# A change to a kernel

A Trainium2 kernel in raw Bass. Each change is traced through the code before it is run; then its result is given, and at the end why.

## The inputs

The reference program's inputs, by name, type and shape:

~~~text
x: float32 [8, 256, 128]
ctx_1024: float32 [8, 256, 128]
L0_attn_W_dkv: float32 [128, 32]
L0_attn_W_uk: float32 [32, 512]
L0_attn_W_uv: float32 [32, 512]
L0_attn_W_dq: float32 [128, 64]
L0_attn_W_uq: float32 [64, 512]
L0_attn_W_qr: float32 [64, 256]
L0_attn_W_kr: float32 [128, 32]
L0_attn_W_out: float32 [512, 128]
L0_attn_idx_wq: float32 [128, 256]
L0_attn_idx_wk: float32 [128, 64]
L0_attn_idx_w: float32 [4]
L0_attn_raw_delta: float32 [16]
L0_ffn_gate_w: float32 [8, 128]
L0_ffn_w1: float32 [8, 128, 512]
L0_ffn_b1: float32 [8, 512]
L0_ffn_w2: float32 [8, 512, 128]
L0_ffn_b2: float32 [8, 128]
~~~

## The kernel

This version passes the check below. Parts that the changes do not touch are left out, as marked.

~~~python
from contextlib import ExitStack
import numpy as np
import concourse.bass as bass
from concourse import mybir
from concourse.mybir import EngineType
ALU = mybir.AluOpType
ACT = mybir.ActivationFunctionType
F32 = mybir.dt.float32
BF16 = mybir.dt.bfloat16
U32 = mybir.dt.uint32
F32R = mybir.dt.float32r
I32 = mybir.dt.int32
AX = mybir.AxisListType.X
NB, L, DM = 8, 256, 128
NH, CKV, DR, DH, CQ = 8, 32, 32, 64, 64
WIN, FAR = 64, 32
NIH = 4
RH, RD = 16, 8
NE, FF = 8, 512
# ... lines 20 to 24 left out
SCALE = (DH + DR) ** -0.5
EPS = 1e-5
TAKEN = -3.4e38
NS = 20
SCORES_AT = (5.5, 6, 7, 8, 9.5, 10.5, 11.5, 12.5)
LEAD_A, LEAD_C, LEAD_D = 2, 2, 4
# ... lines 31 to 47 left out
def plan():
    at, free = {}, [(step, s) for step in range(2, NB) for s in TILE_SLOTS] + [(NB, s) for s in END_SLOTS]
# ... lines 50 to 55 left out
    gather, first, second, third = {}, {}, {}, {}
    for n in range(DENSE):
        g = GROUP_OF[n]
        if g < ALONE:
            step, s = ends[g]
# ... lines 61 to 65 left out
def constants():
# ... lines 67 to 81 left out
    two = lambda a, b: np.stack([a, b], 3).reshape(128, -1)
# ... lines 83 to 94 left out
    scale = base[None, None, :] ** (t[..., None] / 512.0)
# ... lines 96 to 121 left out
class Sig:
    def __init__(self, sem, per, lead=0):
        self.sem, self.per, self.lead = sem, per, lead
    def at(self, n, k):
        return (n + self.lead) * self.per + k
class Own:
    def __init__(self, eng, sig):
        self.eng, self.sig, self.n, self.k = eng, sig, 0, 0
    def batch(self, s, n):
        self.n = n
        if s < 0:
            assert self.k in (0, self.sig.per), (self.sig.sem.name, self.k, self.sig.per)
            self.k = 0
    def did(self, ins):
        ins.then_inc(self.sig.sem, 1)
        self.k += 1
        return self.k
    def wait(self, k):
        self.eng.wait_ge(self.sig.sem, self.sig.at(self.n, k))
# ... lines 141 to 146 left out
        self.first, self.last = (isinstance(n, int) and n == k for k in (0, NB - 1))
# ... lines 148 to 152 left out
def build(nc, io, out):
    ctx = ExitStack()
    with ctx:
        sb = lambda name, shape, dt=F32: ctx.enter_context(nc.sbuf_tensor(name, shape, dt))
        pb = lambda name: ctx.enter_context(nc.psum_tensor(name, [128, 512], F32))
        def sig(name, per, lead=0):
            return Sig(ctx.enter_context(nc.semaphore(name)), per, lead)
        con = constants()
        cat, parts = {}, []
        at = 0
# ... lines 163 to 173 left out
        C = lambda name, rows=128: cst[0:rows, cat[name][0]:cat[name][1]]
# ... lines 175 to 180 left out
        wuqT = early_s[:, 576:832].rearrange("p (a c) -> p a c", c=CQ)
        wukvT = early_s[:, 832:1088].rearrange("p (a c) -> p a c", c=CKV)
        wout = early_s[:, 1088:1600].rearrange("p (a c) -> p a c", c=DM)
        wqr = early_s[0:CQ, 1600:1856]
# ... lines 185 to 187 left out
        absq = early_w[0:CQ, 1536:1792]
        wdq, wdqT = early_w[:, 1792:1856], early_w[0:CQ, 1856:1984]
        wq_all = sb("wq_all", [128, 512])
        wvo = sb("wvo", [64, 4, DM])
        dl = sb("dl", [128, 6, 17])
        rot_c, rot_s = sb("rot_c", [128, 3, 2, 32]), sb("rot_s", [128, 3, 2, 32])
        rank_t = sb("rank_t", [96, FAR])
        rank_u = sb("rank_u", [96, FAR])
# ... lines 196 to 204 left out
        qn = sb("qn", [128, 2, NH, 128])
        pa, pr = sb("pa", [128, 2, 256]), sb("pr", [128, 2, 256])
# ... lines 207 to 209 left out
        ktab = sb("ktab", [128, 2, 96])
        kdn = sb("kdn", [128, 2, 128])
        ktop, krest = sb("ktop", [128, 192]), sb("krest", [128, 192])
        kspl = sb("kspl", [128, 2, 2, 96], F32R)
        kstk = sb("kstk", [128, 2, 2, 96], F32R)
        high = sb("high", [128, 1], U32)
# ... lines 216 to 233 left out
        r1, r2, rkn = (sb(n, [128, 2, DM]) for n in ("r1", "r2", "rkn"))
# ... lines 235 to 244 left out
        before, ones = sb("before", [128, 128], BF16), sb("ones", [128, 128], BF16)
# ... lines 246 to 248 left out
        flag, upto, row0 = sb("flag", [128, most]), sb("upto", [128, most]), sb("row0", [128, NE])
# ... lines 250 to 260 left out
        bG, bS = pb("bG"), pb("bS")
        bM = pb("bM")
        TURNED, LATENT, WEIGHED = 0, 256, 384
        bW = [pb("bW0"), pb("bW1")]
        bC = pb("bC")
        bH = pb("bH")
        bR = pb("bR")
        d_weights, d_out_weights, d_delta, d_late, d_tables = (
            sig(n, 0) for n in ("d_weights", "d_out_weights", "d_delta", "d_late", "d_tables"))
# ... lines 270 to 274 left out
        w_full, w_free = sig("w_full", 7), sig("w_free", 7)
        s_prep = sig("s_prep", 14)
        s_rot, s_sin, s_dl = (sig(n, 1) for n in ("s_rot", "s_sin", "s_dl"))
        s_zero = sig("s_zero", 1)
        s_pass = sig("s_pass", 0)
        a_full = sig("a_full", 15, 2)
        a_free = sig("a_free", 15, 2)
# ... lines 282 to 287 stand in the diff
        g_kv, g_q = sig("g_kv", 1, 1), sig("g_q", 2, 1)
        g_spl, g_top = sig("g_spl", 5, 1), sig("g_top", 1, 1)
        o_ready = sig("o_ready", 6, 2)
        g_full = sig("g_full", 12, 2)
# ... lines 292 to 331 left out
        def first_bank(g, t):
            return bH if g < ALONE else (bH, bG)[t % 2]
        def program(stage_a, stage_b, stage_c, stage_d, tile_list, tile, collect, summed, means, normed, dense, dense_end):
            listed = {GROUPS[g][0][-1] + 2: g for g in range(len(GROUPS))}
            for step in range(-2, NB + 1):
                def batch(k):
                    n = step + k
                    return Inst(n, n % 2, n // 2) if 0 <= n < NB else None
                for s in range(NS):
                    def run(f, at_, k, lead, low=0):
                        for own, i in ((at_ + lead, batch(k)), (at_ + lead - NS, batch(k + 1))):
                            if i is not None and own >= low:
                                if own == low:
                                    f(low - 1, i)
                                f(own, i)
# ... lines 347 to 363 stand in the diff
                        tile(*TILE_AT[step, s + 0.5], 0)
                        tile(*TILE_AT[step, s + 0.5], 1)
                    if (step, s) in GATHER_AT:
                        collect(GATHER_AT[step, s])
                    if (step, s) in SUM_AT:
                        summed(SUM_AT[step, s])
                    if (step, s) in MEAN_AT:
                        means(MEAN_AT[step, s])
                    if (step, s) in NORM_AT:
                        normed(NORM_AT[step, s])
# ... lines 374 to 392 left out
        def _(sp):
            for s_ in d_put + d_out:
                sp.sem_inc(s_.sem, s_.per * s_.lead)
# ... lines 396 to 409 left out
            load(d_out_weights, OUT_WEIGHTS, (
                (wqr[:, :], io["W_qr"]), (wout[:, :, :], io["W_out"].rearrange("(c p) n -> p c n", p=128)),
            ))
            sp.dma_start(xn[:, 0, :, :], io["x"][0].rearrange("(t p) d -> p t d", p=128)).then_inc(d_x[0].sem, 16)
            load(d_late, LATE, (
# ... lines 415 to 417 left out
            load(d_tables, TABLES, (
                (cst[:, at_[1]:], con_dram[:, at_[1]:]),
                (idxw[:, :], io["idx_w"].rearrange("(o n) -> o n", o=1).broadcast_to([128, NIH])),
            ))
            def stage_a(s, i):
                if s == 2 and not i.last:
                    q = 1 - i.par
                    sp.wait_ge(a_full.sem, a_full.at(i.n - 1, 1))
                    sp.dma_start(xn[:, q, :, :], io["x"][i.n + 1].rearrange("(t p) d -> p t d", p=128)).then_inc(d_x[q].sem, 16)
                if s == 13:
                    row = slots_dram[i.par]
                    put = row[0:128 * FAR].rearrange("(p j) -> p j", j=FAR)
                    sp.wait_ge(a_slot.sem, a_slot.at(i.n, 2))
                    sp.dma_start(put, ja[:, :]).then_inc(d_put[i.par].sem, 16)
                    put = row[128 * FAR:].rearrange("(p j) -> p j", j=FAR)
                    sp.dma_start(put, jb[:, :]).then_inc(d_put[i.par].sem, 16)
                    sp.wait_ge(d_put[i.par].sem, d_put[i.par].at(i.half, 32))
                    sp.wait_ge(o_ready.sem, o_ready.at(i.n - 1, 6))
                    sp.dma_start(sidx[:, :], row.rearrange("(o n) -> o n", o=1).broadcast_to([128, (L - WIN) * FAR])).then_inc(d_idx[i.par].sem, 16)
            def stage_b(s, i):
                if s == 2:
# ... lines 439 to 445 stand in the diff
                            m = min(4, n - r)
                            sp.dma_start(xs_dram[g][128 * r:128 * (r + m), :].rearrange("(p r) d -> p (r d)", p=128),
                                         zt[:, 0:128 * m]).then_inc(d_clear.sem, 16)
            def stage_c(s, i):
# ... lines 450 to 510 left out
            program(stage_a, stage_b, stage_c, stage_d, tile_list, tile, collect, summed, means, normed, dense, dense_end)
# ... lines 512 to 514 left out
        def _(pool):
            for s_ in (own_ga, g_kv, g_q, g_spl, own_gc, r_k, r_q, r_v):
                pool.sem_inc(s_.sem, s_.per * s_.lead)
            nc.gpsimd.memset(kdn[:, :, 32:96], 0.0).then_inc(s_zero.sem, 1)
            nc.gpsimd.memset(cnm[:, :, :, :], 0.0).then_inc(s_zero.sem, 1)
# ... lines 520 to 526 stand in the diff
            hv = lambda ap: ap.rearrange("p (h a d) -> p h a d", a=2, d=16)
            def stage_a(s, i):
                oa.batch(s, i.n)
                if s == 6:
                    pool.wait_ge(a_soft.sem, a_soft.at(i.n, 3))
                    pool.wait_ge(a_full.sem, a_full.at(i.n - 1, 11))
                    pool.wait_ge(g_spl.sem, g_spl.at(i.n - 1, 5))
                    a = oa.did(TT(ktab[:, :, 32:64], kr[:, :, :], ka[:, :, :], ALU.add))
                    b = oa.did(TT(ktab[:, :, 64:80], kr[:, :, 16:32], ka[:, :, 16:32], ALU.add))
                    b = oa.did(TT(ktab[:, :, 80:96], kr[:, :, 0:16], ka[:, :, 0:16], ALU.add))
                    c = oa.did(nc.gpsimd.tensor_copy(kdn[:, :, 0:32], ktab[:, :, 0:32]))
                    oa.wait(b)
                    d = oa.did(TT(kg1[:, :, :], ktab[:, :, 32:64], rot_c[:, 2, :, :], ALU.mult))
                    e = oa.did(TT(kg2[:, :, :], ktab[:, :, 64:96], rot_s[:, 2, :, :], ALU.mult))
                    oa.wait(e)
# ... lines 542 to 547 stand in the diff
                    oa.wait(a)
                    n4 = hv(pr[:, t, :])
                    pool.wait_ge(g_q.sem, g_q.at(i.n, t))
                    for kind in range(2):
                        if kind == 1:
                            oa.wait(oa.k)
                        c4 = hv(rot_c[:, kind, t, :]).broadcast_to([128, NH, 2, 16])
                        s4 = hv(rot_s[:, kind, t, :]).broadcast_to([128, NH, 2, 16])
                        a = oa.did(TT(hv(g1[:, :]), n4, c4, ALU.mult))
                        for h in range(2):
                            b = oa.did(TT(hv(g2[:, :])[:, :, h, :], n4[:, :, 1 - h, :], s4[:, :, h, :], ALU.mult))
                        oa.wait(b)
                        u, v = (g[:, :].rearrange("p (h d) -> p h d", d=32) for g in (g1, g2))
                        if kind == 0:
                            oa.did(TT(qn[:, t, :, 32:64], u, v, ALU.add))
                            oa.did(TT(qn[:, t, :, 64:96], u, v, ALU.add))
                        else:
                            TT(qn[:, t, :, 96:128], u, v, ALU.add).then_inc(g_q.sem, 1)
                if s == 11:
                    pool.wait_ge(g_kv.sem, g_kv.at(i.n, 1))
                    pool.wait_ge(g_full.sem, g_full.at(i.n - 2, 12))
                    table = ktab[:, :, :].rearrange("p t c -> p (t c)")
                    pool.wait_ge(g_top.sem, g_top.at(i.n, 1))
                    TT(krest[:, :], table, ktop[:, :], ALU.subtract).then_inc(g_spl.sem, 1)
                    pool.wait_ge(g_spl.sem, g_spl.at(i.n, 1))
                    two = lambda ap: ap.rearrange("p (t c) -> p t c", t=2)
                    nc.gpsimd.tensor_copy(kspl[:, i.par, 0, :], ktop[:, 0:96]).then_inc(g_spl.sem, 1)
                    nc.gpsimd.tensor_copy(kspl[:, i.par, 1, :], krest[:, 0:96]).then_inc(g_spl.sem, 1)
                    pool.wait_ge(g_spl.sem, g_spl.at(i.n, 3))
                    nc.gpsimd.tensor_copy(kstk[0:64, i.par, :, :], two(ktop[0:64, :])).then_inc(g_spl.sem, 1)
                    pool.wait_ge(g_spl.sem, g_spl.at(i.n, 4))
                    nc.gpsimd.tensor_copy(kstk[64:128, i.par, :, :], two(krest[0:64, :])).then_inc(g_spl.sem, 1)
                    pool.wait_ge(g_spl.sem, g_spl.at(i.n, 5))
            def stage_b(s, i):
                pass
            def rotate(dst, src, cos, sin, t1, t2, done):
# ... lines 584 to 590 left out
                TT(dst, t1[:, :, :], t2[:, :, :], ALU.add).then_inc(done.sem, 1)
            def stage_c(s, i):
# ... lines 593 to 598 left out
                if s == 0:
                    pool.wait_ge(c_av.sem, c_av.at(i.n - 1, 2))
                    pool.sem_inc(s_pass.sem, 1)
                    heads = lambda ap: ap.rearrange("p t (g v e) -> p t g v e", v=4, e=RD)
                    for v in range(4):
                        nc.gpsimd.tensor_copy(heads(cnm[:, :, v, :])[:, :, :, v, :],
                                              heads(cn[:, i.par, :, :])[:, :, :, v, :]).then_inc(r_v.sem, 1)
# ... lines 606 to 638 left out
            def summed(n):
# ... lines 640 to 645 left out
                gates = v8[:, n, :, 0:2].rearrange("p t (r o) -> p r t o", o=1).broadcast_to([128, 2, 2, DM])
                os_.wait(os_.did(TT(rows, rows, gates, ALU.mult)))
                os_.wait(os_.did(TT(a, rows[:, 0, :, :], rows[:, 1, :, :], ALU.add)))
                TT(a, a, x2[:, n, :, :], ALU.add).then_inc(f_sum.sem, 1)
            def means(n):
                pass
            def normed(n):
                p = n % 2
                pool.wait_ge(f_root.sem, f_root.at(n, 1))
                for t in range(2):
                    nc.gpsimd.tensor_scalar(acc[:, p, t, :], acc[:, p, t, :], fmv[:, t, 0:1], fln[:, 5, t:t + 1],
                                            ALU.subtract, ALU.mult).then_inc(f_ln.sem, 1)
# ... lines 658 to 661 left out
            program(stage_a, stage_b, stage_c, stage_d, tile_list, tile, collect, summed, means, normed, dense, dense_end)
            assert (oa.k, oc.k) == (own_ga.per, own_gc.per), ("own_ga", oa.k, own_ga.per)
        @block.tensor
        def _(pe):
            for s_ in (a_full, g_full, s_full, m_full, c_full, c_av, r_full):
                pe.sem_inc(s_.sem, s_.per * s_.lead)
            MM = nc.tensor.matmul
            ident = C("ident")
            def flip(dst, src, n, lo=0):
                return MM(dst, src, ident[lo:lo + n, lo:lo + n], is_transpose=True, start=True, stop=True)
            pe.wait_ge(d_weights.sem, WEIGHTS)
            for c in range(4):
                last = flip(bG[:, 64 * c:64 * c + 64], wuq[:, 128 * c:128 * c + 128], CQ)
            last.then_inc(w_full.sem, 1)
            for j, w in enumerate((wuk, wuv)):
                for c in range(4):
                    last = flip(bR[:, 32 * (4 * j + c):32 * (4 * j + c) + 32], w[:, 128 * c:128 * c + 128], CKV)
# ... lines 679 to 702 stand in the diff
                    pe.wait_ge(c_ret.sem, c_ret.at(*held["retained"]))
                if "logits" in held:
                    pe.wait_ge(r_lg.sem, r_lg.at(held["logits"], 1))
                if "counts" in held:
# ... lines 707 to 712 left out
            def stage_a(s, i):
                p = i.par
                def bank(u):
                    if u >= 2:
                        pe.wait_ge(a_free.sem, a_free.at(i.n, u - 1))
                    else:
                        pe.wait_ge(a_free.sem, a_free.at(i.n - 1, 14 + u))
                    return bW[(u + p) % 2]
                full = lambda ins: ins.then_inc(a_full.sem, 1)
# ... lines 722 to 733 stand in the diff
                                  start=True, stop=True)
                    full(last)
# ... lines 736 to 741 stand in the diff
                    for c in range(2):
                        for r in range(2):
                            lo = 64 * r
                            last = MM(both[r][:, 128 * c:128 * c + 128], qiT[lo:lo + 64, c, 0:128], kiT[lo:lo + 64, 0:128],
# ... lines 746 to 748 left out
                if s == 4.5:
                    both = bank(5), bank(6)
                    for c in range(2):
                        for r in range(2):
                            lo = 64 * r
                            last = MM(both[r][0:64, 192 * c:192 * c + 192], qiT[lo:lo + 64, c, 128:192], kiT[lo:lo + 64, :],
                                      start=True, stop=True)
# ... lines 756 to 761 stand in the diff
                if s == 6:
                    w = bank(9)
                    for t in range(2):
                        MM(w[:, 64 * t:64 * t + 64], xT[:, 128 * t:128 * t + 128], wkv[:, :], start=True, stop=True)
                    for c in range(6):
# ... lines 767 to 772 stand in the diff
                    for t in range(2):
                        last = flip(w[:, 128 * t:128 * t + 128], kdn[:, t, :], 128)
                    full(last)
                if s in (12, 12.5, 14, 14.5):
                    t = (int(s) - 12) // 2
                    pe.wait_ge(g_q.sem, g_q.at(i.n, t + 1))
                    for hg in [int(2 * s) % 2]:
                        w = bank(11 + 2 * t + hg)
                        for h in range(4):
                            last = flip(w[:, 128 * h:128 * h + 128], qn[:, t, 4 * hg + h, :], 128)
                        full(last)
            def gather(i, tile):
# ... lines 785 to 787 left out
                if g == 0:
                    pe.wait_ge(g_spl.sem, g_spl.at(i.n, 5))
                pe.wait_ge(g_out.sem, g_out.at(i.n, g))
                w = bG
# ... lines 792 to 798 left out
                for n, (table, kt) in enumerate(products):
                    last = MM(w[0:96, :], table, oh[:, pair % 2, kt, SLOTS * (tile % 2):SLOTS * (tile % 2) + SLOTS],
                              start=(n == 0), stop=(n == len(products) - 1))
                last.then_inc(g_full.sem, 1)
            def scores(i, tile):
# ... lines 804 to 810 left out
                if tile < T0:
                    MM(bS[:, o:o + 96], q, kd[:, p, 0:96], start=True, stop=True).then_inc(s_full.sem, 1)
# ... lines 813 to 846 left out
            def stage_b(s, i):
# ... lines 848 to 860 left out
                if 1 <= s <= NT + 1:
                    pe.wait_ge(m_out.sem, m_out.at(i.n, s - 1))
                    pe.sem_inc(s_pass.sem, 1)
# ... lines 864 to 870 left out
            def stage_c(s, i):
# ... lines 872 to 876 left out
                def bank(use):
                    u = C_AT[use]
                    emptied(C_USES[u - 1][0], i.n if u >= 1 else i.n - 1)
                    return bC
                full = lambda ins: ins.then_inc(c_full.sem, 1)
                if s == 0:
                    w = bank("out")
                    pe.wait_ge(m_out.sem, m_out.at(i.n, 17))
                    for t in range(2):
                        for h in range(4):
                            last = MM(w[:, 128 * t:128 * t + 128], ots[:, h, 128 * t:128 * t + 128], wvo[:, h, :],
                                      start=(h == 0), stop=(h == 3))
# ... lines 889 to 894 stand in the diff
                        last = flip(w[:, 128 * g:128 * g + 128], rks[:, t, g, :, :].rearrange("p a d -> p (a d)"), 128)
                    full(last)
                if s == -1:
                    w = bank("state")
                    full(MM(w[:, 0:128], rkn[:, 0, :], cn[:, p, 0, :], start=True, stop=True))
# ... lines 900 to 903 left out
                if s in (9, 14):
# ... lines 905 to 909 left out
                    if t == 1:
                        MM(bR[:, o:o + 128], st[:, :], qT[:, :], start=True, stop=True, skip_group_check=True)
                    held["retained"] = (i.n, t + 1)
                    for v in range(4):
                        for g in range(4):
                            last = MM(bR[32 * g:32 * g + 32, o:o + 128], cnm[:, t, v, 32 * g:32 * g + 32],
# ... lines 916 to 942 left out
            def stage_d(s, i):
# ... lines 944 to 950 left out
                if s == 2 and i.n != DENSE:
# ... lines 952 to 957 left out
                    MM(bR[:, 32:40], ones[:, :], hot[:, 1, :], start=False, stop=True, skip_group_check=True).then_inc(r_full.sem, 1)
# ... lines 959 to 974 left out
            def first(g, k):
# ... lines 976 to 1016 left out
            def dense(e):
                if e < NE:
                    t = TILES + e
                    pe.wait_ge(d_wt[t % NW].sem, d_wt[t % NW].at(t // NW, 16))
                    for half in range(2):
# ... lines 1022 to 1026 left out
                        for f in range(2):
                            lo = 256 * half + 128 * f
                            last = MM(w[:, 256 * f:256 * f + 256], wt[:, t % NW, lo:lo + 128], x2T[:, :], start=True, stop=True)
                        last.then_inc(e_first.sem, 1)
                if e >= 1:
# ... lines 1032 to 1038 left out
                    for r in range(2):
                        for f in range(4):
                            last = MM(bW[u % 2][:, 128 * r:128 * r + 128], hs[:, u % 2, f, 128 * r:128 * r + 128],
# ... lines 1042 to 1053 left out
            program(stage_a, stage_b, stage_c, stage_d, tile_list, tile, collect, summed, means, normed, dense, dense_end)
        @block.scalar
        def _(act):
            for s_ in (a_free, a_soft, own_aa, s_exp, m_out, c_freeA, c_ret, ln_rs, own_ac, r_ex, own_ad, f_rs):
                act.sem_inc(s_.sem, s_.per * s_.lead)
            AC = nc.scalar.activation
            copy = nc.scalar.copy
            act.wait_ge(d_delta.sem, DELTA)
            AC(dl[:, 1, :], dl[:, 0, :], ACT.Exp, scale=-1.0).then_inc(s_sin.sem, 1)
            act.wait_ge(s_dl.sem, 1)
            AC(dl[:, 4, :], dl[:, 2, :], ACT.Sin).then_inc(s_sin.sem, 1)
            AC(dl[:, 5, :], dl[:, 3, :], ACT.Sin).then_inc(s_sin.sem, 1)
            nc.scalar.preload_act_table_set("natural_log_exp_and_others")
            def empty(k, pairs):
                act.wait_ge(w_full.sem, k)
                for dst, src in pairs:
                    last = copy(dst, src)
                last.then_inc(w_free.sem, 1)
# ... lines 1072 to 1087 stand in the diff
                p = i.par
                full = lambda u: act.wait_ge(a_full.sem, a_full.at(i.n, u + 1))
                free = lambda ins: ins.then_inc(a_free.sem, 1)
                ring = lambda u: bW[(u + p) % 2]
                oa.batch(s, i.n)
# ... lines 1093 to 1104 stand in the diff
                        if r == 0:
                            act.wait_ge(own_va.sem, own_va.at(i.n, 0))
                        free(AC(ra[:, r::2, :], ring(3 + r)[:, 0:256].rearrange("p (c n) -> p c n", c=2), ACT.Relu))
                if s == 4.5:
                    for r in range(2):
                        full(5 + r)
                        free(AC(rb[:, r::2, :], ring(5 + r)[0:64, 0:384].rearrange("p (c n) -> p c n", c=2), ACT.Relu))
                if s in (5, 5.5):
                    for t in [int(2 * s) - 10]:
                        full(7 + t)
                        w = ring(7 + t)
                        act.wait_ge(g_q.sem, g_q.at(i.n - 1, t + 1))
                        act.wait_ge(a_full.sem, a_full.at(i.n, 0))
                        copy(qn[:, t, :, 0:32], w[:, 0:256].rearrange("p (h c) -> p h c", c=32))
                        k = oa.did(AC(pa[:, t, :], w[:, 256:512], ACT.Abs))
                        free(AC(pr[:, t, :], w[:, 256:512], ACT.Relu))
                        oa.wait(k)
                        k = oa.did(AC(pa[:, t, :], pa[:, t, :], ACT.Exp, scale=-1.0))
                        oa.wait(k)
                        AC(pa[:, t, :], pa[:, t, :], ACT.Ln, bias=1.0).then_inc(a_soft.sem, 1)
                if s == 6:
# ... lines 1126 to 1128 left out
                    act.wait_ge(g_spl.sem, g_spl.at(i.n, 0))
                    copy(ktab[:, :, 0:32], kv[:, :, 0:32])
                    act.wait_ge(m_full.sem, m_full.at(i.n - 2, 17))
                    copy(ckw[:, p, :, :], w[0:96, 128:320].rearrange("p (c n) -> p c n", c=6))
                    k = oa.did(AC(ka[:, :, :], kv[:, :, 32:64], ACT.Abs))
                    free(AC(kr[:, :, :], kv[:, :, 32:64], ACT.Relu))
                    oa.wait(k)
# ... lines 1136 to 1141 stand in the diff
                if s in (12, 12.5, 14, 14.5):
                    t = (int(s) - 12) // 2
                    for hg in [int(2 * s) % 2]:
                        u = 11 + 2 * t + hg
                        full(u)
                        dst = qall[:, p, 1024 * t:1024 * t + 1024].rearrange("p (t h) -> p h t", h=NH)[:, 4 * hg:4 * hg + 4, :]
                        free(copy(dst, ring(u)[:, :].rearrange("p (h t) -> p h t", h=4)))
            def stage_b(s, i):
# ... lines 1150 to 1152 left out
                if s == int(s):
                    if s < NT:
# ... lines 1155 to 1157 left out
                        AC(pp[:, s % 2, 0:w], bS[:, 0:w] if s < T0 else pp[:, s % 2, :], ACT.Exp, scale=1.0 if s < T0 else -1.0,
# ... lines 1159 to 1163 left out
                if 1 <= s <= NT + 1:
                    act.wait_ge(m_full.sem, m_full.at(i.n, s))
                    if s <= T0:
                        last = copy(pts[0:96, 0:128], bM[0:96, 0:128])
                    elif s <= NT:
                        last = copy(pts[:, :], bM[:, 0:256])
                    if T0 <= s < NT:
                        last = copy(vgs[:, s % 2, :], bM[:, LATENT:LATENT + 128])
# ... lines 1172 to 1177 left out
            def rsqrt_start(i, k):
# ... lines 1179 to 1181 left out
                AC(lnv[:, 2, :], lnv[:, 1, :], ACT.Exp, scale=-0.5).then_inc(ln_rs.sem, 1)
            def stage_c(s, i):
# ... lines 1184 to 1200 left out
                if s in (4.5, 9):
                    full("queries0" if s == 4.5 else "queries1")
                    for v in range(4):
                        last = AC(qV[:, :, v, :], bC[:, :].rearrange("p (g c) -> p g c", g=4), ACT.Copy,
                                  scale=C("variant")[:, v:v + 1])
# ... lines 1206 to 1213 left out
            def stage_d(s, i):
                if s == 0:
                    act.wait_ge(r_lg.sem, r_lg.at(i.n, 1))
                    AC(ex[:, :, :], lg[:, :, :], ACT.Exp).then_inc(r_ex.sem, 1)
# ... lines 1218 to 1234 left out
            def means(n):
                act.wait_ge(f_st.sem, f_st.at(n, 1))
                od.batch(-1, n)
                od.wait(od.did(AC(fln[:, 1, :], fln[:, 0, :], ACT.Ln)))
                AC(fln[:, 2, :], fln[:, 1, :], ACT.Exp, scale=-0.5).then_inc(f_rs.sem, 1)
# ... lines 1240 to 1255 left out
            program(stage_a, stage_b, stage_c, stage_d, tile_list, tile, collect, summed, means, normed, dense, dense_end)
            assert oa.k == own_aa.per and oc.k == own_ac.per, (oa.k, oc.k)
        @block.vector
        def _(dve):
            for s_ in (own_va, g_top, r_ks, r_qs, top_a, top_b, a_slot, o_ready, g_out, s_max, s_rec, s_nrm, c_freeV, ln_st, own_vc,
                       c_x1, c_x2, r_lg, r_m, r_place, own_vd, own_vf, f_st, ln_root):
                dve.sem_inc(s_.sem, s_.per * s_.lead)
            TT, TS, STT = nc.vector.tensor_tensor, nc.vector.tensor_scalar, nc.vector.scalar_tensor_tensor
            prep = Own(dve, s_prep)
            def link(ins):
                prep.wait(prep.did(ins))
            dve.wait_ge(s_zero.sem, 4)
            nc.vector.memset(rank_t[0:32, :], 1.0)
            dve.wait_ge(s_sin.sem, 1)
            link(TS(dl[:, 2, :], dl[:, 1, :], 1.0, None, ALU.add))
            link(nc.vector.reciprocal(dl[:, 1, :], dl[:, 2, :]))
            link(TS(dl[:, 2, :], dl[:, 1, :], -2 * np.pi, np.pi, ALU.mult, ALU.add))
            link(TS(dl[:, 2, :], dl[:, 2, :], 3.1415925, -3.1415925, ALU.min, ALU.max))
            TS(dl[:, 3, :], dl[:, 1, :], -np.pi, None, ALU.mult).then_inc(s_dl.sem, 1)
            dve.wait_ge(s_sin.sem, 3)
            link(TT(dl[:, 1, :], dl[:, 5, :], dl[:, 5, :], ALU.mult))
            link(TS(dl[:, 0, :], dl[:, 1, :], -2.0, 1.0, ALU.mult, ALU.add))
            link(TS(dl[:, 1, :], dl[:, 4, :], -1.0, None, ALU.mult))
            wide = lambda ap: ap.rearrange("p (g d) -> p g d", d=16)
            cd, sd = (dl[:, k:k + 1, 0:16].broadcast_to([128, 12, 16]) for k in (0, 1))
            rc, rs = (r[:, :, :, :].rearrange("p k t (h d) -> p (k t h) d", d=16) for r in (rot_c, rot_s))
            rt = wide(rot_t[:, :])
            dve.wait_ge(d_tables.sem, TABLES)
            link(TT(rc, wide(C("cos2")), cd, ALU.mult))
            link(TT(rt, wide(C("sin2")), sd, ALU.mult))
            link(TT(rc, rc, rt, ALU.subtract))
# ... lines 1287 to 1303 stand in the diff
            flat = lambda ap: ap.rearrange("p t c -> p (t c)")
            twice = lambda x: x[:, :, :].rearrange("p t (g o d) -> p (t g) o d", g=4, o=1).broadcast_to([128, 8, 2, 32])
            def split(top, rest, x, done, first):
                mask = high[:, 0:1].rearrange("p (a b c) -> p a b c", a=1, b=1) if len(x.shape) == 4 else high[:, 0:1]
                TT(top.bitcast(U32), x.bitcast(U32), mask.broadcast_to(list(x.shape)), ALU.bitwise_and).then_inc(done.sem, 1)
                dve.wait_ge(done.sem, first)
                TT(rest, x, top, ALU.subtract).then_inc(done.sem, 1)
            def weighted(raw, dst, cut, n):
                k = ov.did(TS(dst, raw[:, 0, :], idxw[0:n, 0:1], None, ALU.mult))
                for h in range(1, NIH):
                    ov.wait(k)
                    k = ov.did(STT(dst, raw[:, h, :], idxw[0:n, h:h + 1], dst, ALU.mult, ALU.add))
# ... lines 1316 to 1332 left out
            def stage_a(s, i):
                ov.batch(s, i.n)
                if s == 4:
                    dve.wait_ge(a_free.sem, a_free.at(i.n, 5))
                    weighted(ra, sa[:, :], C("cut_a"), 128)
# ... lines 1338 to 1348 stand in the diff
                        top(i, ka_, top_a, sa[:, :], va, ia)
                    if 0 <= kb_ < 11:
                        top(i, kb_, top_b, sbb[:, :], vb, ib)
                if s == 12:
                    dve.wait_ge(d_put[1 - i.par].sem, d_put[1 - i.par].at(i.half - 1 + i.par, 32))
                    dve.wait_ge(top_a.sem, top_a.at(i.n, 11))
# ... lines 1355 to 1360 stand in the diff
                    return
                if s in (1.25, 3.25, 5.25, 7.25, 9.25, 11.25):
                    s = int(s)
                    c = s // 2
# ... lines 1365 to 1369 left out
                    last = TS(oh[:, c % 2, 0, :], src, C("key_no")[:, keys:keys + 1], None, ALU.is_equal)
                    if c >= 4:
                        last = TS(oh[:, c % 2, 1, :], src, C("key_no")[:, 2:3], None, ALU.is_equal)
                    last.then_inc(o_ready.sem, 1)
                    return
                if s == int(s) + 0.75 and s < NT:
# ... lines 1376 to 1381 left out
                    TS(ppn[:, t % 2, 0:w], pp[:, t % 2, 0:w], rls[:, t % 2:t % 2 + 1], None,
                       ALU.mult).then_inc(s_nrm.sem, 1)
# ... lines 1384 to 1394 left out
                if T0 <= s + 1 < NT:
# ... lines 1396 to 1398 left out
                    TT(gs[:, g % 2, :].rearrange("p (t j) -> p t j", j=FAR),
                       bG[0:96, :].rearrange("p (t j) -> p t j", j=FAR),
                       rank_t[:, :].rearrange("p (o j) -> p o j", o=1).broadcast_to([96, TQ, FAR]),
                       ALU.mult).then_inc(g_out.sem, 1)
            def moments(own, y, stats, m, ln, done):
                for t in range(2):
                    k = own.did(nc.vector.bn_stats(stats[:, t, :], y[:, t, :]))
                own.wait(k)
# ... lines 1407 to 1409 left out
                own.wait(k)
                TS(ln[:, 0, :], m[:, :, 1], EPS, None, ALU.add).then_inc(done.sem, 1)
            def root(own, ln, done):
                own.wait(own.did(STT(ln[:, 3, :], ln[:, 2, :], -0.5, ln[:, 0, :], ALU.mult, ALU.mult)))
                own.wait(own.did(TT(ln[:, 4, :], ln[:, 3, :], ln[:, 2, :], ALU.mult)))
                STT(ln[:, 5, :], ln[:, 4, :], 1.5, ln[:, 2, :], ALU.add, ALU.mult).then_inc(done.sem, 1)
            def normalise(own, i, k, x, y, m, ln, done):
# ... lines 1417 to 1419 left out
                TS(x[:, 1, :], y[:, 1, :], m[:, 1, 0:1], ln[:, 5, 1:2], ALU.subtract, ALU.mult).then_inc(done.sem, 1)
            def stage_c(s, i):
# ... lines 1422 to 1425 left out
                two = lambda ap: ap.rearrange("p (t c) -> p t c", t=2)
# ... lines 1427 to 1467 left out
            def router(i):
# ... lines 1469 to 1492 left out
                TT(hot[:, :, :], hm[:, i.par, 0, :, :], hm[:, i.par, 1, :, :], ALU.add).then_inc(r_m.sem, 1)
# ... lines 1494 to 1505 left out
            def stage_d(s, i):
# ... lines 1507 to 1515 left out
                if s == 3 and i.n != DENSE:
# ... lines 1517 to 1521 left out
                    TT(taken[:, :], bR[:, 32:40], since, ALU.add).then_inc(r_place.sem, 1)
            ol, os_ = Own(dve, own_vl), Own(dve, own_vs)
            def tile_list(g):
# ... lines 1525 to 1556 left out
                TS(lrow[:, g, :], owner[:, :], NE - 1.0, None, ALU.min).then_inc(l_row.sem, 1)
            def tile(g, k, q):
# ... lines 1559 to 1566 left out
                if q == 1 and 0 <= k < n:
# ... lines 1568 to 1572 left out
                    TT(ot[:, t % NO, :], w, wt[:, t % NW, B2_AT:], ALU.add).then_inc(t_out.sem, 1)
# ... lines 1574 to 1588 left out
            def dense(e):
# ... lines 1590 to 1598 left out
                if e >= 1:
# ... lines 1600 to 1604 left out
                    dve.sem_inc(e_out.sem, 1)
            def dense_end():
# ... lines 1607 to 1611 left out
                for r in range(2):
                    TS(accd[:, r, :], accd[:, r, :], fmv[:, r, 0:1], fln[:, 5, r:r + 1], ALU.subtract, ALU.mult).then_inc(e_ln.sem, 1)
            program(stage_a, stage_b, stage_c, stage_d, tile_list, tile, collect, summed, means, normed, dense, dense_end)
            assert ov.k == own_va.per and oc.k == own_vc.per, (ov.k, oc.k)
WEIGHTS, OUT_WEIGHTS, DELTA, LATE, TABLES = 16 * 6, 16 * 2, 16 * 2, 16 * 5, 16 * 2
# ... lines 1617 to 1641 left out
~~~

## The check

Each version is built for the chip and then run in the instruction-level simulator with its race detector on. The run must end, and the outputs must be finite and agree with the reference within bounds. A version can fail by a data race, a semaphore race, a deadlock, NaN or inf, wrong values, a read of memory that it has not written, or a refusal by the build. The simulator fills memory that was never written with NaN and refuses most reads of bytes that still belong to an earlier tile.

## Change 1, to the kernel above

~~~diff
--- before.py
+++ after.py
@@ -282,6 +282,7 @@
         own_aa = sig("own_aa", 6, 1)
         a_soft = sig("a_soft", 3, 1)
         own_va = sig("own_va", 10, 1)
+        own_vq, v_q = sig("own_vq", 8), sig("v_q", 1)
         top_a, top_b = sig("top_a", 11, 1), sig("top_b", 11, 1)
         a_slot = sig("a_slot", 2, 1)
         own_ga = sig("own_ga", 24, 1)
@@ -347,17 +348,25 @@
                     def part(q):
                         if (step, s) in TILE_AT:
                             tile(*TILE_AT[step, s], q)
-                    run(stage_a, s, 1, LEAD_A)
+                    if step == 0 and s == 1:
+                        for own in (1, 1.5):
+                            stage_a(own, batch(1))
+                    if step != -1 or s < NS - LEAD_A:
+                        run(stage_a, s, 1, LEAD_A)
                     run(stage_c, s, -1, LEAD_C, FIRST_C)
                     run(stage_b, s, 0, 0)
                     run(stage_d, s, -2, LEAD_D)
                     part(0)
                     run(stage_b, s + 0.25, 0, 0)
-                    run(stage_a, s + 0.5, 1, LEAD_A)
+                    if step != -1 or s < NS - LEAD_A:
+                        run(stage_a, s + 0.5, 1, LEAD_A)
                     run(stage_c, s + 0.5, -1, LEAD_C, FIRST_C)
                     run(stage_d, s + 0.5, -2, LEAD_D)
                     run(stage_b, s + 0.75, 0, 0)
                     part(1)
+                    if step == 0 and s == 0:
+                        for own in (-1, 0):
+                            stage_a(own, batch(1))
                     if s == LIST_SLOT and step in listed:
                         tile_list(listed[step])
                     if (step, s + 0.5) in TILE_AT:
@@ -439,7 +448,7 @@
                     sp.wait_ge(c_av.sem, c_av.at(i.n - 2, 2))
                     sp.dma_start(xr[:, i.par, :, :], io["x"][i.n].rearrange("(t p) d -> p t d", p=128)).then_inc(d_cx[i.par].sem, 16)
                     sp.dma_start(cn[:, i.par, :, :], io["ctx"][i.n].rearrange("(t p) d -> p t d", p=128)).then_inc(d_cx[i.par].sem, 16)
-                if s == 3 and i.first:
+                if s == 3 and i.n == 1:
                     sp.wait_ge(s_zero.sem, 4)
                     for g, (_, n) in enumerate(GROUPS):
                         for r in range(0, n, 4):
@@ -520,7 +529,7 @@
             nc.gpsimd.memset(high[:, :], 0xFFFFF000).then_inc(s_zero.sem, 1)
             nc.gpsimd.memset(zt, 0.0).then_inc(s_zero.sem, 1)
             pool.wait_ge(s_zero.sem, 4)
-            pool.wait_ge(s_rot.sem, 2)
+            pool.wait_ge(s_rot.sem, 1)
             TT = nc.gpsimd.tensor_tensor
             oa = Own(pool, own_ga)
             oc = Own(pool, own_gc)
@@ -542,6 +551,12 @@
                     TT(kdn[:, :, 96:128], kg1[:, :, :], kg2[:, :, :], ALU.add).then_inc(g_kv.sem, 1)
                 if s in (7, 9):
                     t = (s - 7) // 2
+                    if i.first and t == 1:
+                        pool.wait_ge(v_q.sem, 1)
+                        pool.sem_inc(own_ga.sem, 9)
+                        oa.k += 9
+                        pool.sem_inc(g_q.sem, 1)
+                        return
                     pool.wait_ge(a_soft.sem, a_soft.at(i.n, t + 1))
                     pool.wait_ge(a_full.sem, a_full.at(i.n, 0))
                     a = oa.did(TT(pr[:, t, :], pr[:, t, :], pa[:, t, :], ALU.add))
@@ -679,24 +694,25 @@
             last.then_inc(w_full.sem, 1)
             flip(bS[0:CQ, 0:128], wdq[:, :], 128)
             flip(bS[:, 128:136], gate[:, :], NE).then_inc(w_full.sem, 1)
-            pe.wait_ge(w_free.sem, 3)
-            for h in range(NH):
-                lo = 64 * (h % 2)
-                last = MM((bM, bC)[h % 2][0:CQ, 32 * (h // 2):32 * (h // 2) + 32], wuqT[lo:lo + 64, h // 2, :], wukvT[lo:lo + 64, h // 2, :],
-                          start=True, stop=True)
-            last.then_inc(w_full.sem, 1)
-            pe.wait_ge(d_out_weights.sem, OUT_WEIGHTS)
-            for j in range(2):
-                for h in range(j, NH, 2):
-                    lo, r = 64 * j, 32 * j
-                    last = MM(bW[j][r:r + CKV, 128 * (h // 2):128 * (h // 2) + 128], wukvT[lo:lo + 64, 4 + h // 2, :],
-                              wout[lo:lo + 64, h // 2, :], start=True, stop=True)
+            def absorb():
+                pe.wait_ge(w_free.sem, 3)
+                for h in range(NH):
+                    lo = 64 * (h % 2)
+                    last = MM((bM, bC)[h % 2][0:CQ, 32 * (h // 2):32 * (h // 2) + 32], wuqT[lo:lo + 64, h // 2, :], wukvT[lo:lo + 64, h // 2, :],
+                              start=True, stop=True)
                 last.then_inc(w_full.sem, 1)
-            pe.wait_ge(w_free.sem, 4)
-            MM(bG[:, 0:256], wdqT[:, :], absq[:, :], start=True, stop=True)
-            MM(bG[:, 256:512], wdqT[:, :], wqr[:, :], start=True, stop=True).then_inc(w_full.sem, 1)
-            pe.wait_ge(w_free.sem, 7)
-            pe.wait_ge(d_late.sem, LATE)
+            def query_weights():
+                pe.wait_ge(d_out_weights.sem, OUT_WEIGHTS)
+                pe.wait_ge(w_free.sem, 4)
+                MM(bG[:, 0:256], wdqT[:, :], absq[:, :], start=True, stop=True)
+                MM(bG[:, 256:512], wdqT[:, :], wqr[:, :], start=True, stop=True).then_inc(w_full.sem, 1)
+            def out_weights():
+                for j in range(2):
+                    for h in range(j, NH, 2):
+                        lo, r = 64 * j, 32 * j
+                        last = MM((bC, bH)[j][r:r + CKV, 128 * (h // 2):128 * (h // 2) + 128], wukvT[lo:lo + 64, 4 + h // 2, :],
+                                  wout[lo:lo + 64, h // 2, :], start=True, stop=True)
+                    last.then_inc(w_full.sem, 1)
             held = {}
             def emptied_r():
                 if "retained" in held:
@@ -722,12 +738,15 @@
                 if s == 0:
                     w = bank(0)
                     pe.wait_ge(d_x[p].sem, d_x[p].at(i.half, 16))
-                    pe.wait_ge(w_free.sem, 7)
                     for t in range(2):
                         last = flip(w[:, 128 * t:128 * t + 128], xn[:, p, t, :], 128)
                     full(last)
+                    if i.first:
+                        absorb()
                 if s == 1:
                     w = bank(1)
+                    if i.first:
+                        pe.wait_ge(d_late.sem, LATE)
                     pe.wait_ge(a_free.sem, a_free.at(i.n, 1))
                     for c in range(2):
                         last = MM(w[:, 192 * c:192 * c + 192], iwq[:, 128 * c:128 * c + 128], xT[:, 64:256],
@@ -736,6 +755,8 @@
                 if s == 1.5:
                     w = bank(2)
                     full(MM(w[:, 0:192], iwk[:, :], xT[:, 0:192], start=True, stop=True))
+                    if i.first:
+                        query_weights()
                 if s == 3:
                     pe.wait_ge(a_free.sem, a_free.at(i.n, 3))
                     both = bank(3), bank(4)
@@ -756,6 +777,8 @@
                             if c == 1:
                                 full(last)
                 if s in (5, 5.5):
+                    if i.first:
+                        pe.wait_ge(w_free.sem, 5)
                     for t in [int(2 * s) - 10]:
                         w = bank(7 + t)
                         full(MM(w[:, :], xT[:, 128 * t:128 * t + 128], wq_all[:, :], start=True, stop=True))
@@ -767,6 +790,8 @@
                         last = MM(w[0:96, 128 + 32 * c:160 + 32 * c], xT[:, 32 * c:32 * c + 96], wkv[:, 0:32],
                                   start=True, stop=True)
                     full(last)
+                    if i.first:
+                        out_weights()
                 if s == 9:
                     w = bank(10)
                     pe.wait_ge(g_kv.sem, g_kv.at(i.n, 1))
@@ -889,6 +914,8 @@
                     full(last)
                 if s in (-2, -1.5):
                     t = int(2 * s + 4)
+                    if i.first and t == 0:
+                        pe.wait_ge(w_free.sem, 7)
                     w = bank(f"keys{t}")
                     pe.wait_ge(r_ks.sem, r_ks.at(i.n, 2))
                     for g in range(4):
@@ -1072,16 +1099,13 @@
             empty(1, [(wuqT[:, :, :], bG[:, 0:256].rearrange("p (c n) -> p c n", c=4))])
             empty(2, [(wukvT[:, :, :], bR[:, 0:256].rearrange("p (c n) -> p c n", c=8))])
             empty(3, [(wdqT[:, :], bS[0:CQ, 0:128]), (gateT[:, :], bS[:, 128:136])])
-            act.wait_ge(w_full.sem, 4)
-            heads = absq[:, :].rearrange("q (c j n) -> q j c n", j=2, n=CKV)
-            for j in range(2):
-                last = AC(heads[:, j, :, :], (bM, bC)[j][0:CQ, 0:128].rearrange("q (c n) -> q c n", c=4), ACT.Copy,
-                          scale=SCALE)
-            last.then_inc(w_free.sem, 1)
-            for j in range(2):
-                r = slice(32 * j, 32 * j + CKV)
-                empty(5 + j, [(wvo[r, :, :], bW[j][r, :].rearrange("p (c n) -> p c n", c=4))])
-            empty(7, [(wq_all[:, :], bG[:, :])])
+            def absorbed():
+                act.wait_ge(w_full.sem, 4)
+                heads = absq[:, :].rearrange("q (c j n) -> q j c n", j=2, n=CKV)
+                for j in range(2):
+                    last = AC(heads[:, j, :, :], (bM, bC)[j][0:CQ, 0:128].rearrange("q (c n) -> q c n", c=4), ACT.Copy,
+                              scale=SCALE)
+                last.then_inc(w_free.sem, 1)
             oa = Own(act, own_aa)
             oc = Own(act, own_ac)
             def stage_a(s, i):
@@ -1093,12 +1117,16 @@
                 if s == 0:
                     full(0)
                     free(copy(xT[:, :], ring(0)[:, 0:256]))
+                    if i.first:
+                        absorbed()
                 if s == 1:
                     full(1)
                     free(copy(qiT[:, :, :], ring(1)[:, 0:384].rearrange("p (c n) -> p c n", c=2)))
                 if s == 1.5:
                     full(2)
                     free(copy(kiT[:, :], ring(2)[:, 0:192]))
+                    if i.first:
+                        empty(5, [(wq_all[:, :], bG[:, :])])
                 if s == 3:
                     for r in range(2):
                         full(3 + r)
@@ -1136,6 +1164,10 @@
                     k = oa.did(AC(ka[:, :, :], ka[:, :, :], ACT.Exp, scale=-1.0))
                     oa.wait(k)
                     AC(ka[:, :, :], ka[:, :, :], ACT.Ln, bias=1.0).then_inc(a_soft.sem, 1)
+                if s == 7 and i.first:
+                    for j in range(2):
+                        r = slice(32 * j, 32 * j + CKV)
+                        empty(6 + j, [(wvo[r, :, :], (bC, bH)[j][r, :].rearrange("p (c n) -> p c n", c=4))])
                 if s == 9:
                     full(10)
                     copy(kd[:, p, :], ring(10)[:, 0:256]).then_inc(a_free.sem, 1)
@@ -1287,17 +1319,46 @@
             link(TT(rs, wide(C("ssin2")), cd, ALU.mult))
             link(TT(rt, wide(C("scos2")), sd, ALU.mult))
             TT(rs, rs, rt, ALU.add).then_inc(s_rot.sem, 1)
-            for lo in (32, 64):
-                r = slice(lo, lo + 32)
-                link(TS(rank_u[r, :], C("rank_a")[r, :], dl[r, 0, 16:17], None, ALU.mult))
-                last = STT(rank_t[r, :], C("rank_b")[r, :], dl[r, 1, 16:17], rank_u[r, :], ALU.mult, ALU.add)
-            last.then_inc(s_rot.sem, 1)
-            nc.vector.memset(ones[:, :], 1.0)
-            nc.vector.memset(row0[:, :], 0.0)
-            nc.vector.tensor_copy(before[:, :], C("before"))
-            dve.wait_ge(s_rot.sem, 2)
+            dve.wait_ge(s_rot.sem, 1)
             dve.wait_ge(d_late.sem, LATE)
-            assert prep.k == s_prep.per, prep.k
+            def ranks():
+                for lo in (32, 64):
+                    r = slice(lo, lo + 32)
+                    link(TS(rank_u[r, :], C("rank_a")[r, :], dl[r, 0, 16:17], None, ALU.mult))
+                    last = STT(rank_t[r, :], C("rank_b")[r, :], dl[r, 1, 16:17], rank_u[r, :], ALU.mult, ALU.add)
+                last.then_inc(s_rot.sem, 1)
+                nc.vector.memset(ones[:, :], 1.0)
+                nc.vector.memset(row0[:, :], 0.0)
+                nc.vector.tensor_copy(before[:, :], C("before"))
+                dve.wait_ge(s_rot.sem, 2)
+                assert prep.k == s_prep.per, prep.k
+            def second_half():
+                oq = Own(dve, own_vq)
+                hv = lambda ap: ap.rearrange("p (h a d) -> p h a d", a=2, d=16)
+                dve.wait_ge(a_soft.sem, a_soft.at(0, 2))
+                oq.wait(oq.did(TT(pr[:, 1, :], pr[:, 1, :], pa[:, 1, :], ALU.add)))
+                n4 = hv(pr[:, 1, :])
+                one, two = (r[:, :, :].rearrange("p t d -> p (t d)") for r in (r1, r2))
+                u, v = (r.rearrange("p (h d) -> p h d", d=32) for r in (one, two))
+                for kind in range(2):
+                    if kind == 1:
+                        oq.wait(oq.k)
+                    c4 = hv(rot_c[:, kind, 1, :]).broadcast_to([128, NH, 2, 16])
+                    s4 = hv(rot_s[:, kind, 1, :]).broadcast_to([128, NH, 2, 16])
+                    oq.did(TT(hv(one), n4, c4, ALU.mult))
+                    for h in range(2):
+                        k = oq.did(TT(hv(two)[:, :, h, :], n4[:, :, 1 - h, :], s4[:, :, h, :], ALU.mult))
+                    oq.wait(k)
+                    if kind == 0:
+                        oq.did(TT(qn[:, 1, :, 32:64], u, v, ALU.add))
+                        oq.did(TT(qn[:, 1, :, 64:96], u, v, ALU.add))
+                    else:
+                        TT(qn[:, 1, :, 96:128], u, v, ALU.add).then_inc(v_q.sem, 1)
+            def top_keys(i):
+                dve.wait_ge(g_kv.sem, g_kv.at(i.n, 1))
+                dve.wait_ge(g_spl.sem, g_spl.at(i.n - 1, 5))
+                TT(ktop[:, :].bitcast(U32), ktab[:, :, :].rearrange("p t c -> p (t c)").bitcast(U32), high[:, 0:1].broadcast_to([128, 192]),
+                   ALU.bitwise_and).then_inc(g_top.sem, 1)
             ov, oc = Own(dve, own_va), Own(dve, own_vc)
             def settled():
                 dve.sem_inc(s_pass.sem, 1)
@@ -1338,11 +1399,8 @@
                 if s == 5:
                     dve.wait_ge(a_free.sem, a_free.at(i.n, 7))
                     weighted(rb, sbb[:, :], C("cut_b", 64), 64)
-                if s == 9:
-                    dve.wait_ge(g_kv.sem, g_kv.at(i.n, 1))
-                    dve.wait_ge(g_spl.sem, g_spl.at(i.n - 1, 5))
-                    TT(ktop[:, :].bitcast(U32), ktab[:, :, :].rearrange("p t c -> p (t c)").bitcast(U32), high[:, 0:1].broadcast_to([128, 192]),
-                       ALU.bitwise_and).then_inc(g_top.sem, 1)
+                if s == 9 and not i.first:
+                    top_keys(i)
                 for d in range(2) if s == int(s) else ():
                     ka_, kb_ = 2 * (s - 5) + d, 2 * (s - 6) + d
                     if 0 <= ka_ < 11:
@@ -1355,6 +1413,10 @@
                     nc.vector.tensor_copy(ja[:, :], ia[:, :]).then_inc(a_slot.sem, 1)
                     dve.wait_ge(top_b.sem, top_b.at(i.n, 11))
                     nc.vector.tensor_copy(jb[:, :], ib[:, :]).then_inc(a_slot.sem, 1)
+                    if i.first:
+                        second_half()
+                        top_keys(i)
+                        ranks()
             def stage_b(s, i):
                 p = i.par
                 if s < 0:
~~~

### Trace

1. Hunks in order.
 - Semaphores `own_vq` (8) and `v_q` (1) are added.
 - `program` skips `stage_a` at step -1 for s >= 18. Batch 1's own slots -1, 0 are emitted at the end of step 0, s=0, and 1, 1.5 at the start of step 0, s=1.
 - The SP clear from `zt` moves to batch 1.
 - The pool preamble waits `s_rot` 1 instead of 2.
 - Pool's s=9 for batch 0 becomes a wait on `v_q`, `sem_inc(own_ga, 9)` and `sem_inc(g_q, 1)`.
 - PE weight work becomes `absorb` (bM, bC), `query_weights` (bG) and `out_weights` (bC, bH instead of bW), called at batch 0's s=0, 1.5 and 6. A wait on `w_free` 5 is new, and those on `w_free` 7 and on `d_late` move.
 - ACT gets matching evacuations at s=0, 1.5 and 7.
 - DVE gets `ranks`, `second_half` and `top_keys`, run at the end of s=12 for batch 0. `second_half` uses r1 and r2 as scratch.

2. Schedule. `run(stage_a, s, 1, 2)` gives own = s+2 for `batch(1)` and s-18 for `batch(2)`. At step -2, `batch(2)` is batch 0: s=18 gives -1 and 0, s=19 gives 1, and the half call gives 1.5. That step is untouched. At step -1, batch 0 runs 2 to 19.5, and the skipped calls would have been batch 0's 20 to 21.5 and batch 1's -1 to 1.5. Batch 0's last printed slot is 14.5, so the restored calls matter only for batch 1.

3. At step 0, s=0 batch 1 first sees own=2 and 2.5, then -1 and 0. At s=1 it sees 1, 1.5, then 3. Is anything at 2 harmed by coming before 0? SP's s=2 waits `a_full.at(0, 1)` and loads x[2] into xn[0], a batch-0 condition. No other printed code acts at 2. `batch(2, 1)` changes only n; the later `batch(-1, 1)` finds k at `per` and resets it. Every engine calls the same `program`, so emission order agrees across queues. Own=0.5 is omitted and no printed branch uses it.

4. Weight counts. PE raises `w_full` to 3 in the preamble, 4 in `absorb`, 5 in `query_weights`, 6 and 7 in `out_weights`. ACT waits 1, 2, 3, then 4 in `absorbed`, `empty(5, wq_all)`, and `empty(6 + j)`. `w_free` follows 1 to 7 in that order. Both sides meet 7.

5. Could these waits cycle? PE s=0 flips x, increments `a_full`, then `absorb` waits `w_free` 3, from ACT's preamble. ACT s=0 copies xT, then waits 4. PE s=1.5 waits `w_free` 4, which ACT issues at its s=0. PE s=5 waits 5, from ACT at 1.5. `keys0` of batch 0 waits 7, from ACT s=7. Each target is earlier in emission order, so no cycle.

6. PSUM. bG held the wuq flips, emptied by `w_free` 1, so `query_weights` after 4 is clear. bC is written by `absorb`, read by ACT before `w_free` 4, and rewritten by `out_weights` after PE passed 4 and 5. While ACT reads bC after `w_full` 6, PE writes bH, another bank. Stage C of batch 0 first takes bC at own -2, guarded by `w_free` 7 on PE; `wvo` is used later still. bM is guarded by the wait on 4. bW is no longer weight scratch, so `bank(0)` needs only the `a_free` lead: at(-1, 14) = 29, under the initial 30.

7. Operands. `iwq` at s=1 is behind the moved `d_late` wait. `wqr` and `wout` are behind `d_out_weights`, waited in `query_weights` before `out_weights`. `wq_all` is read at s=5 behind `w_free` 5. Could early_s, early_w or absq be overwritten before s=6? They share bytes with something only the left-out lines 175 to 187 would show; nothing printed shows a writer.

8. DVE `second_half`. It waits `a_soft.at(0, 2)`. ACT issues pr's Relu and pa's Exp and Ln before that increment, so pa and pr of t=1 are complete. Its `did` calls: 1 add; kind 0 has 3 multiplies and 2 adds; kind 1 has 2+1=3 multiplies. That gives 9 against `sig("own_vq", 8)`. Is this a refusal? `per` is used only in `at` with n=0 and lead 0, where `at` returns k, and in the assert of `batch`, which `oq` never calls. No assert compares `oq.k`. The value 9 is simply reached; no fault.

9. Ordering inside it: the first add is waited, kind 0's multiplies by `oq.wait(k)`, its adds before kind 1 overwrites the scratch by `oq.wait(oq.k)`. All operands start at partition 0 in SBUF, so the two-quadrant hazard is absent. r1 and r2 are [128, 2, 128], flattened to 256, matching `hv`. Their stage C writers on Pool come after Pool's `v_q` wait. DVE reads rot_c and rot_s after `dve.wait_ge(s_rot.sem, 1)`.

10. Does Pool's wait deadlock? Pool s=9 waits DVE s=12. DVE up to there needs `a_free` 5 and 7, its own top loops, and the `d_put` lead. Pool s=6 already gave `g_kv`. Of Pool's signals PE s=9 needs `g_kv` only, and PE s=12 needs `g_q`, which comes later. `top_keys` then feeds Pool s=11. No cycle.

11. Pool counts. One half has 1+5+3 = 9 `did` calls, matching `sem_inc(own_ga, 9)` and `oa.k += 9`; s=6 gives 6, total 24. All earlier `own_ga` increments are waited: the last `oa.wait(b)` of kind 1 covers 15. Good.

12. `g_q` is less neat. The t=0 half ends in `TT(qn[:, 0, :, 96:128]...).then_inc(g_q.sem, 1)`, and the early `return` skips `pool.wait_ge(g_q.sem, g_q.at(i.n, t))`. Can `pool.sem_inc(g_q.sem, 1)` land first and let PE's s=12 wait on at(0, 1) = 3 pass early? The Trainium skill's PSUM page warns that a sequencer-only increment can fire before an earlier engine instruction completes. `v_q` comes from DVE's s=12, whose printed waits do not depend on that TT. In time, DVE's chain (22 top rounds and eight-op rotation) ends well after one Pool add. Whether `sem_inc` is such a sequencer instruction, or travels in the engine's order, is not printed. This stays a possible semaphore race, not a certain one.

13. The rest of the second half: PE s=14 waits at(0, 2) = 4, needing both increments, so qn of t=1 is ordered by `v_q`. Batch 1's ACT write to pr and pa t=1 waits `g_q.at(0, 2)` too.

14. `ranks`: the two `link` calls keep `prep.k` at its total, so `s_prep.per` holds. rank_t is first read on DVE in stage B, after `dve.wait_ge(s_rot.sem, 2)`. Pool reads only rot_c and rot_s, complete at `s_rot` 1. `ones` and `before` are issued on DVE long before `r_m` lets PE read them. `row0` likewise.

15. Clear. SP's stage B of batch 1 at s=3 is step 1, s=3. Stage D of batch 0 begins at step 1, s=16, so the clear is issued earlier. `i.n == 1` occurs once.

16. Forecast. The counts, banks and schedule agree. The riskiest new access is `second_half`'s write to qn t=1 with its handover through Pool; `pool.wait_ge(v_q.sem, 1)` before the `g_q` increment closes it. The remaining doubts are the `g_q` increment of step 12 and the unseen sharing of early_s. Neither is shown to fail, so a pass is the likelier result, a semaphore race next.

Verdict before the run: it passes the check (chance of passing: 60 in 100).

### Result

The version failed with a semaphore race.

~~~text
SemaphoreRace: PE (I-2318) waits for semaphore $135 g_q >= 3, which can be met by Pool (I-1369) (incremented it to 3) and also by Pool (I-1372) (incremented it to 4): on hardware the wait may pass after either.
~~~

## Trying a fix

Step 12 found this. I-2318 is PE's wait at(0, 1) = 3, I-1369 the t=0 rotation's last `TT`, and I-1372 the bare `pool.sem_inc(g_q.sem, 1)`. Pool must wait for 3 before that increment; `own_ga` needs nothing similar, as its first 15 are already waited.

~~~diff
--- before.py
+++ after.py
@@ -556,4 +556,5 @@
                         pool.sem_inc(own_ga.sem, 9)
                         oa.k += 9
+                        pool.wait_ge(g_q.sem, g_q.at(i.n, t))
                         pool.sem_inc(g_q.sem, 1)
                         return
~~~

With i.n = 0 and t = 1 the new wait is for 3, which the lead of 2 and the t=0 `TT` supply. The increment to 4 is then ordered after the one PE counted. No count changes, and the awaited `TT` stands earlier in Pool's queue, so no deadlock follows. The remaining risk is a fault hidden behind this one, such as early_s or `zt` sharing bytes with a later tensor in left-out lines. Chance of passing: 85 in 100.

The patched version passed the check.

The pass confirms that `pool.wait_ge(g_q.sem, g_q.at(i.n, t))` closes the race; the patched version was not run on a chip. It cures the fault with no order beyond need: Pool again holds until its own last add for t=0 is counted, as in the passing kernel, and DVE keeps the moved half. The wait could equally stand before `pool.wait_ge(v_q.sem, 1)`. The feared byte sharing of early_s or `zt` did not show in this run.

## Why change 1 failed

The message reports that either of two increments can meet PE's wait for 3. An increment that such a wait did not count must be ordered after that wait or after the increments that it counted. In the passing kernel Pool's own wait at t=1 gave that order. The Trainium skill's PSUM page classes semaphore ops as sequencer-only, able to fire while earlier engine work is in flight. A chip could therefore let PE transpose `qn` t=0 before columns 96 to 127 land, if `v_q` is already set (not run).

The trace in hindsight. Step 12 had the fault in hand and left it as "a possible semaphore race, not a certain one". It weighed how long DVE's chain lasts and said that whether `sem_inc` is a sequencer instruction "is not printed". The skill's PSUM page does say so of semaphore ops. Its "eight-op rotation" is also a miscount: `second_half` has nine `did` calls, as step 8 says, and one final add. Duration is no defence here; what settles the case is a wait that covers the t=0 add, or an explicit drain, between the two increments, and the printed `return` stands before the one on `g_q`.

Step 16 then ranked a pass first, and offered `pool.wait_ge(v_q.sem, 1)` as closing the handover. That wait orders the t=1 half alone and says nothing of the t=0 add.

Step 13 holds. ACT's batch-1 slot-5 wait, `g_q.at(i.n - 1, t + 1)` with t=0, also asks for 3, but ACT has by then passed `full(13)` of batch 0, which PE raises only after its own wait for 4, so both increments precede it. Step 11's count of 15 and total of 24 recount correctly.

To carry over. When a bare `sem_inc` on an engine's queue replaces an instruction's own completion increment, look at every wait that counts only the earlier increments of that semaphore. Where the new increment could also meet that wait, and does not already precede it, it must be ordered after that wait or after the increments that it counted; a wait for them on the engine's own queue is one way. How long another engine's signal takes does not order them.
